# A change to a kernel

A Trainium2 kernel in Tile for eight cores. Each change is traced through the code before it is run; then its result is given, and at the end why.

## The inputs

From the reference program:

~~~python
kernel_name = 'mk_adaln_d1_jaxref_r4_e1bc7a'
_drawn_inputs = setup_float32
def setup_float32(seed: int=0):
    np.random.seed(seed)
    _w = jnp.asarray
    def _L0_attn_setup():
        import jax, jax.numpy as jnp
        import numpy as np
        B, S, HID = (4, 256, 256)
        H, D = (16, 64)
        NEG_INF = -10000000000.0
        def rope_alternate(inputs, position, min_timescale=1.0, max_timescale=10000.0):
            d = inputs.shape[-1]
            half = d // 2
            fraction = 2.0 * jnp.arange(half, dtype=jnp.float32) / d
            timescale = min_timescale * (max_timescale / min_timescale) ** fraction
            sinusoid = position[:, :, None, None] / timescale
            sin, cos = (jnp.sin(sinusoid), jnp.cos(sinusoid))
            first, second = jnp.split(inputs, 2, axis=-1)
            return jnp.concatenate([(first * cos - second * sin).astype(inputs.dtype), (second * cos + first * sin).astype(inputs.dtype)], axis=-1)
        key = jax.random.key(0)
        k1, k2, k3 = jax.random.split(key, 3)
        x = jax.random.normal(k1, (B, S, HID), dtype=jnp.float32)
        wqkv = jax.random.normal(k2, (HID, 3 * H * D), dtype=jnp.float32) * (1.0 / np.sqrt(HID))
        wo = jax.random.normal(k3, (H * D, HID), dtype=jnp.float32) * (1.0 / np.sqrt(H * D))
        return {'x': x, 'wqkv': wqkv, 'wo': wo}
    _L0_attn_in = _L0_attn_setup()
    def _L0_ffn_setup():
        import jax, jax.numpy as jnp
        import numpy as np
        NUM_EXPERTS = 8
        HIDDEN = 256
        FFN = 1024
        BATCH = 2
        SEQ = 512
        key = jax.random.key(0)
        k_x, k_g, k_u, k_d = jax.random.split(key, 4)
        scale_in = 1.0 / np.sqrt(HIDDEN)
        scale_mid = 1.0 / np.sqrt(FFN)
        return {'hidden_states': jax.random.normal(k_x, (BATCH, SEQ, HIDDEN), dtype=jnp.float32), 'Wg': jax.random.normal(k_g, (NUM_EXPERTS, HIDDEN, FFN), dtype=jnp.float32) * scale_in, 'Wu': jax.random.normal(k_u, (NUM_EXPERTS, HIDDEN, FFN), dtype=jnp.float32) * scale_in, 'Wd': jax.random.normal(k_d, (NUM_EXPERTS, FFN, HIDDEN), dtype=jnp.float32) * scale_mid}
    _L0_ffn_in = _L0_ffn_setup()
    _L0_c = _w((lambda *s: np.random.randn(*s).astype(np.float32) * 0.05)(8, 256))
    _L0_wmod = _w((lambda *s: np.random.randn(*s).astype(np.float32) * 0.05)(256, 6 * 256) * 256 ** (-0.5))
    _d = {'L0_attn_x': _L0_attn_in['x'], 'L0_attn_wqkv': _L0_attn_in['wqkv'], 'L0_attn_wo': _L0_attn_in['wo'], 'L0_ffn_Wg': _L0_ffn_in['Wg'], 'L0_ffn_Wu': _L0_ffn_in['Wu'], 'L0_ffn_Wd': _L0_ffn_in['Wd'], 'L0_c': _L0_c, 'L0_wmod': _L0_wmod}
    _x0 = _d['L0_attn_x']
    _d['L0_attn_x'] = jax.random.normal(jax.random.fold_in(jax.random.key(0), 1), (8, 512, 256), dtype=_x0.dtype)
    del _x0
    return _d
def setup_float32(seed=0):
    import zlib
    import numpy as np
    out = dict(_drawn_inputs(seed))
    spreads = {}
    factors = {}
    for name, (base, spread) in spreads.items():
        noise = np.random.default_rng([zlib.crc32(name.encode()), seed]).standard_normal(out[name].shape)
        drawn = base * np.exp(spread * noise) if base else spread * noise
        out[name] = jnp.asarray(drawn.astype(out[name].dtype))
    for name, factor in factors.items():
        out[name] = (out[name] * factor).astype(out[name].dtype)
    return out
def setup_inputs():
    return {k: jnp.asarray(v).astype(jnp.bfloat16) for k, v in setup_float32(0).items()}
~~~

## The kernel

This version passes the check below.

~~~python
import contextlib
import numpy as np
import ml_dtypes
import concourse.bass as bass
import concourse.tile as tile
from concourse import mybir
BF16 = mybir.dt.bfloat16
F32 = mybir.dt.float32
ALU = mybir.AluOpType
ACTF = mybir.ActivationFunctionType
P = 128
S = 512
NB = 4
HID = 256
KC = 2
H = 16
D = 64
FQ = H * D
E = 8
FFN = 1024
FT = FFN // P
EPS = 1e-5
def input_shard_spec():
    b = ("core_a", "core_b", "hbm")
    return {"L0_attn_x": (b, None, None), "L0_c": (b, None)}
def _rope_tables():
    half = D // 2
    fraction = 2.0 * np.arange(half, dtype=np.float64) / D
    timescale = 10000.0**fraction
    ang = np.arange(S, dtype=np.float64)[None, :] / timescale[:, None]
    cos, sin = np.cos(ang), np.sin(ang)
    ct = np.concatenate([cos] * 4, axis=0)
    st = np.concatenate([sin] * 4, axis=0)
    t = np.stack([ct, st, -st], axis=1).reshape(P, 3, 2, S // 2)
    return np.ascontiguousarray(t.transpose(0, 2, 1, 3)).reshape(P, 3 * S).astype(ml_dtypes.bfloat16)
class DstSplit:
    def __init__(self, halves):
        self.halves = halves
    def __getitem__(self, key):
        p, k, cols = key
        n = S // 2
        a = cols.start // n
        return self.halves[a][p, k, cols.start - a * n : cols.stop - a * n]
def kernel(tc, ins, outs):
    nc = tc.nc
    x_d, wqkv_d, wo_d = ins["L0_attn_x"], ins["L0_attn_wqkv"], ins["L0_attn_wo"]
    wg_d, wu_d, wd_d = ins["L0_ffn_Wg"], ins["L0_ffn_Wu"], ins["L0_ffn_Wd"]
    c_d, wmod_d = ins["L0_c"], ins["L0_wmod"]
    out = outs[0]
    rope_d = nc.inline_tensor(_rope_tables(), name="rope_tables")
    with contextlib.ExitStack() as stack:
        stack.enter_context(tc.manual_schedule())
        cp = stack.enter_context(tc.sbuf_pool(name="const", bufs=1))
        ps = stack.enter_context(tc.psum_pool(name="ps", bufs=1))
        def bank(tag, shape, dtype, bufs=1):
            return ps.tile(shape, dtype, name=tag, tag=tag, bufs=bufs)
        x_sb = cp.tile([P, NB, HID], BF16, name="x_sb")
        c_sb = cp.tile([P, KC], BF16, name="c_sb")
        wmod_sb = cp.tile([P, KC, 6 * HID], BF16, name="wmod_sb", tag="W6")
        wqkv_sb = cp.tile([P, KC, 3 * FQ], BF16, name="wqkv_sb", tag="W12")
        rope_sb = cp.tile([P, 2, 3, S // 2], BF16, name="rope_sb")
        wo_sb = cp.tile([P, FT, HID], BF16, name="wo_sb")
        def load_x(eng, hb):
            eng.dma_start(out=x_sb[:, 2 * hb : 2 * hb + 2], in_=x_d[0, hb * 256 : (hb + 1) * 256].rearrange("(i p) d -> p i d", p=P))
        def load_wmod(eng, lo, hi):
            eng.dma_start(out=wmod_sb[:, :, lo:hi], in_=wmod_d[:, lo:hi].rearrange("(k p) f -> p k f", p=P))
        def load_wqkv(eng, lo, hi):
            eng.dma_start(out=wqkv_sb[:, :, lo:hi], in_=wqkv_d[:, lo:hi].rearrange("(k p) f -> p k f", p=P))
        def load_rope(a):
            nc.sync.dma_start(out=rope_sb[:, a], in_=rope_d[:, a * 3 * S // 2 : (a + 1) * 3 * S // 2].rearrange("p (t s) -> p t s", t=3))
        load_x(nc.sync, 0)
        nc.scalar.dma_start(out=c_sb[:], in_=c_d[0].rearrange("(k p) -> p k", p=P))
        load_wmod(nc.sync, 0, 512)
        load_wqkv(nc.sync, FQ, FQ + S)
        load_wqkv(nc.sync, 0, S)
        load_rope(0)
        load_wqkv(nc.sync, FQ + S, 2 * FQ)
        load_wqkv(nc.sync, S, FQ)
        load_x(nc.sync, 1)
        load_wqkv(nc.sync, 2 * FQ, 3 * FQ)
        load_wmod(nc.sync, 512, 1536)
        load_rope(1)
        nc.sync.dma_start(out=wo_sb[:], in_=wo_d.rearrange("(k p) f -> p k f", p=P))
        wg_sb = [cp.tile([P, KC, FFN], BF16, name=f"wg{e}") for e in range(E)]
        wu_sb = [cp.tile([P, KC, FFN], BF16, name=f"wu{e}") for e in range(E)]
        wd_sb = [cp.tile([P, FT, HID], BF16, name=f"wd{e}") for e in range(E)]
        def load_expert(e, what):
            dst, src = ((wg_sb, wg_d), (wu_sb, wu_d), (wd_sb, wd_d))[what]
            nc.sync.dma_start(out=dst[e][:], in_=src[e].rearrange("(k p) f -> p k f", p=P))
        for what in range(3):
            load_expert(0, what)
        wsrc = cp.tile([P, S], BF16, name="wsrc", tag="M1")
        nc.vector.memset(wsrc[:], 0.0)
        ident = cp.tile([P, P], BF16, name="ident")
        nc.gpsimd.memset(ident[:], 0.0)
        nc.gpsimd.affine_select(out=ident[:], in_=ident[:], compare_op=ALU.not_equal, fill=1.0, base=0, pattern=[[-1, P]], channel_multiplier=1)
        mask = cp.tile([P, S], BF16, name="mask")
        nc.gpsimd.memset(mask[:], 0.0)
        nc.gpsimd.affine_select(out=mask[:, S - P : S], in_=mask[:, S - P : S], compare_op=ALU.is_ge, fill=-8e10, base=0, pattern=[[-1, P]], channel_multiplier=1)
        mhalf = cp.tile([P, NB], F32, name="mhalf")
        nc.gpsimd.memset(mhalf[:], -0.5)
        wk = stack.enter_context(tc.sbuf_pool(name="work", bufs=2))
        st = cp.tile([P, NB, 6], F32, name="st")
        mv = cp.tile([P, 2, NB, 2], F32, name="mv")
        rs = cp.tile([P, 2, NB], F32, name="rs")
        def layer_norm_T(src, blocks, dstT, which):
            layer_norm_stats(src, blocks, which)
            layer_norm_apply(src, blocks, dstT, which)
        def layer_norm_stats(src, blocks, which):
            b0, b1 = blocks[0], blocks[-1] + 1
            for b in blocks:
                sb = wk.tile([P, 6], F32, name="bst", tag="bst")
                nc.vector.bn_stats(sb[:], src[:, b, :])
                nc.vector.bn_aggr(mv[:, which, b, :], sb[:])
            nc.gpsimd.tensor_scalar(rs[:, which, b0:b1], in0=mv[:, which, b0:b1, 1], scalar1=EPS, scalar2=None, op0=ALU.add)
            nc.gpsimd.tensor_tensor(rs[:, which, b0:b1], in0=rs[:, which, b0:b1], in1=mhalf[:, b0:b1], op=ALU.pow)
        def layer_norm_x(src, b, which, tag="mx"):
            xn = wk.tile([P, HID], BF16, name="xn")
            nc.vector.tensor_scalar(xn[:], in0=src[:, b, :], scalar1=mv[:, which, b, 0:1], scalar2=rs[:, which, b : b + 1], op0=ALU.subtract, op1=ALU.mult)
            tp = bank(tag, [P, KC, P], BF16)
            for k in range(KC):
                nc.tensor.transpose(tp[:, k, :], xn[:, k * P : (k + 1) * P], ident[:])
            return tp
        def layer_norm_affine(tp, b, dstT, which):
            for k in range(KC):
                nc.scalar.activation(dstT[:, k, b * P : (b + 1) * P], tp[:, k, :], ACTF.Identity, scale=modT[which][:, 2 + k : 3 + k], bias=modT[which][:, k : k + 1])
        def layer_norm_apply(src, blocks, dstT, which):
            for b in blocks:
                layer_norm_affine(layer_norm_x(src, b, which), b, dstT, which)
        HS = S // 2
        qT = [cp.tile([P, H // 4, 2, HS], BF16, name=f"qT{a}") for a in range(2)]
        kT = [cp.tile([P, H // 4, 2, HS], BF16, name=f"kT{a}") for a in range(2)]
        v_sb = [cp.tile([P, H, D + 1], BF16, name=f"v{b}", tag=f"v{b}") for b in range(NB)]
        for b in range(NB):
            nc.gpsimd.memset(v_sb[b][:, :, D : D + 1], 1.0)
        hT = [cp.tile([P, KC, HS], BF16, name=f"hT{a}") for a in range(2)]
        h2T = [cp.tile([P, KC, HS], BF16, name=f"h2T{a}") for a in range(2)]
        x1 = [cp.tile([P, HID], F32, name=f"x1{b}") for b in range(NB)]
        def qk_unit(a, which, tg, dve_add=False):
            dst, base = ((kT[a], FQ), (qT[a], 0))[which]
            A = bank("g", [P, 2, HS], F32, 2)
            for s_ in range(2):
                c0 = base + (2 * tg + s_) * P
                for k in range(KC):
                    nc.tensor.matmul(A[:, s_, :], lhsT=wperm[:, k, c0 : c0 + P], rhs=hT[a][:, k, :], start=(k == 0), stop=(k == KC - 1))
            a_sb = wk.tile([P, 2, HS], BF16, name="a_sb", tag="hh", bufs=4)
            nc.scalar.copy(a_sb[:], A[:])
            t1 = wk.tile([P, 2, HS], BF16, name="t1", tag="s")
            t2 = wk.tile([P, 2, HS], BF16, name="t2", tag="u_sb")
            nc.vector.tensor_tensor(t1[:], in0=a_sb[:], in1=rope_sb[:, a, 0, :].unsqueeze(1).to_broadcast([P, 2, HS]), op=ALU.mult)
            nc.vector.tensor_tensor(t2[:], in0=a_sb[:], in1=rope_sb[:, a, 1:3, :], op=ALU.mult)
            (nc.vector if dve_add else nc.gpsimd).tensor_tensor(dst[:, tg, :, :], in0=t1[:], in1=t2[:, ::-1, :], op=ALU.add)
        def v_unit(b, hh):
            a = b // 2
            vp = bank("g", [P, S], F32, 2)
            for k in range(KC):
                nc.tensor.matmul(vp[:], lhsT=hT[a][:, k, (b % 2) * P : (b % 2 + 1) * P], rhs=wqkv_sb[:, k, 2 * FQ + hh * S : 2 * FQ + (hh + 1) * S], start=(k == 0), stop=(k == KC - 1))
            eng = nc.scalar.copy if (b + hh) % 2 else nc.vector.tensor_copy
            eng(v_sb[b][:, hh * 8 : (hh + 1) * 8, :D], vp[:].rearrange("p (h d) -> p h d", d=D))
        GH = 4
        class Attn:
            def __init__(self, i, wide):
                self.i, self.W = i, (i + 1) * P
                self.wide = wide
                self.nmax = wk.tile([P, H], F32, name="nmax")
                self.rc = wk.tile([P, H], F32, name="rc")
                self.cx = wk.tile([P, H, D], BF16, name="cx", bufs=1)
                self.lgs, self.mls, self.pTs = {}, {}, {}
                self.mxn = 0
            def mx(self, shape, dtype):
                self.mxn += 1
                return bank("acc" if self.wide and self.mxn % 2 else "mx", shape, dtype)
            def lg(self, p):
                i, W = self.i, self.W
                if self.wide and p % 2:
                    banks = [bank("u", [P, S], F32, 2) for _ in range(2)]
                else:
                    banks = [bank(f"lg{o}", [P, S], F32) for o in range(2)]
                tg, j0 = p // 2, (p % 2) * 2
                for half in range((i + 2) // 2):
                    c0, c1 = half * HS, min(W, (half + 1) * HS)
                    for s_ in range(2):
                        for o in range(2):
                            r0 = (j0 + o) * 32
                            nc.tensor.matmul(banks[o][:, c0:c1], lhsT=qT[i // 2][r0 : r0 + 32, tg, s_, (i % 2) * P : (i % 2 + 1) * P], rhs=kT[half][r0 : r0 + 32, tg, s_, : c1 - c0], start=(s_ == 0), stop=(s_ == 1), tile_position=(r0, 0))
                self.lgs[p] = banks
            def ttr(self, p):
                W = self.W
                for o, lg in enumerate(self.lgs.pop(p)):
                    h = 2 * p + o
                    ml = wk.tile([P, S], F32, name="ml")
                    nc.vector.tensor_tensor_reduce(out=ml[:, :W], in0=lg[:, :W], in1=mask[:, S - W : S], scale=-0.125, scalar=3.0e38, op0=ALU.add, op1=ALU.min, accum_out=self.nmax[:, h : h + 1])
                    self.mls[h] = ml
            def ex(self, p):
                i, W = self.i, self.W
                if p % 2 == 0:
                    self.pr = wk.tile([P, GH, W], BF16, name="pr", tag="pr")
                for o in range(2):
                    h = 2 * p + o
                    nc.scalar.activation(self.pr[:, h % GH, :], self.mls.pop(h)[:, :W], ACTF.Exp, scale=-1.0, bias=self.nmax[:, h : h + 1])
                if p % 2:
                    pT = wk.tile([P, GH * (i + 1), P], BF16, name="pT", tag="t" if self.wide and p % 4 == 1 else "pT")
                    nc.sync.dma_start_transpose(pT[:], self.pr[:].rearrange("p g w -> p (g w)"))
                    next_load(self, p)
                    self.pTs[p // 2] = pT
            def pv(self, g):
                i, pT = self.i, self.pTs.pop(g)
                cps = self.mx([P, GH, D + 1], F32)
                for j in range(GH):
                    h = g * GH + j
                    for kb in range(i + 1):
                        nc.tensor.matmul(cps[:, j, :], lhsT=pT[:, j * (i + 1) + kb, :], rhs=v_sb[kb][:, h, :], start=(kb == 0), stop=(kb == i))
                sl = slice(g * GH, (g + 1) * GH)
                nc.vector.reciprocal(self.rc[:, sl], cps[:, :, D])
                nc.vector.tensor_tensor(self.cx[:, sl, :], in0=cps[:, :, :D], in1=self.rc[:, sl].unsqueeze(2).to_broadcast([P, GH, D]), op=ALU.mult)
            def ctp(self):
                cxf = self.cx[:].rearrange("p h d -> p (h d)")
                ctp = self.mx([P, FT, P], BF16)
                for k in range(FT):
                    nc.tensor.transpose(ctp[:, k, :], cxf[:, k * P : (k + 1) * P], ident[:])
                self.cxT = wk.tile([P, FT, P], BF16, name="cxT", bufs=1)
                nc.scalar.copy(self.cxT[:, : FT // 2], ctp[:, : FT // 2])
                nc.scalar.copy(self.cxT[:, FT // 2 :], ctp[:, FT // 2 :])
            def wo(self):
                i = self.i
                wop = self.mx([P, HID], F32)
                for k in range(FT):
                    nc.tensor.matmul(wop[:], lhsT=self.cxT[:, k, :], rhs=wo_sb[:, k, :], start=(k == 0), stop=(k == FT - 1))
                tmp = wk.tile([P, HID], F32, name="tmp", tag="tmp", bufs=1)
                nc.vector.tensor_tensor(tmp[:], in0=wop[:], in1=gates[:, 0, :], op=ALU.mult)
                nc.vector.tensor_tensor(x1[i][:], in0=tmp[:], in1=x_sb[:, i, :], op=ALU.add)
                layer_norm_stats(X1(), [i], 1)
        class X1:
            def __getitem__(self, key):
                return x1[key[1]][:, :]
        LAG = 2
        class Ffn:
            def __init__(self, a, acc):
                self.a, self.acc = a, acc
                self.pairs = [(e, f) for e in range(E) for f in range(0, FT, 2)]
                self.hh = {}
            def up(self, n):
                e, f = self.pairs[n]
                g = bank("g", [P, 2, HS], F32, 2)
                u = bank("u", [P, 2, HS], F32, 2)
                for dstp, w in ((g, wg_sb[e]), (u, wu_sb[e])):
                    for j in range(2):
                        for k in range(KC):
                            nc.tensor.matmul(dstp[:, j, :], lhsT=w[:, k, (f + j) * P : (f + j + 1) * P], rhs=h2T[self.a][:, k, :], start=(k == 0), stop=(k == KC - 1))
                self.g, self.u = g, u
                self.t = wk.tile([P, 2, HS], F32, name="t")
                nc.scalar.activation(self.t[:], g[:], ACTF.Tanh, scale=0.5)
            def gate(self, n, pool_h):
                s = wk.tile([P, 2, HS], BF16, name="s")
                hh = wk.tile([P, 2, HS], BF16, name="hh", bufs=4)
                if pool_h:
                    u_sb = wk.tile([P, 2, HS], BF16, name="u_sb")
                    nc.scalar.copy(u_sb[:], self.u[:])
                nc.vector.scalar_tensor_tensor(s[:], in0=self.t[:], scalar=1.0, in1=self.g[:], op0=ALU.add, op1=ALU.mult)
                if pool_h:
                    nc.gpsimd.tensor_tensor(hh[:], in0=s[:], in1=u_sb[:], op=ALU.mult)
                else:
                    nc.vector.tensor_tensor(hh[:], in0=s[:], in1=self.u[:], op=ALU.mult)
                self.hh[n] = hh
            def down(self, n):
                if n < 0:
                    return
                e, f = self.pairs[n]
                hh = self.hh.pop(n)
                for j in range(2):
                    for b in range(2):
                        nc.tensor.matmul(self.acc[:, b, :], lhsT=hh[:, j, b * P : (b + 1) * P], rhs=wd_sb[e][:, f + j, :], start=(n == 0 and j == 0 and b == 0), stop=(n == len(self.pairs) - 1 and j == 1), skip_group_check=True)
        def finish(a, acc):
            mine = cp.tile([P, 2, HID], BF16, name=f"mine{a}", tag=f"M{a}")
            for b in range(2):
                tmp = wk.tile([P, HID], F32, name="tmp2", tag="tmp", bufs=1)
                nc.vector.tensor_tensor(tmp[:], in0=acc[:, b, :], in1=gates[:, 1, :], op=ALU.mult)
                nc.vector.tensor_tensor(mine[:, b, :], in0=tmp[:], in1=x1[2 * a + b][:], op=ALU.add)
            every = cp.tile([P, 8, 2 * HID], BF16, name=f"every{a}", tag=("W12", "W8")[a])
            with tc.collective(replica_groups=[list(range(8))], shared_outs=[every[:]], sems=1) as cc:
                (recv,) = cc.sems
                inc = cc.remote_dma_broadcast_einops(every[:], mine[:].rearrange("p b d -> p (b d)"), remote_sem=recv, repeat="R p f -> S p R f")
                cc.wait_inc(recv, inc, acquire=[every[:]])
            for r in range(8):
                nc.sync.dma_start(out=out[r, a * HS : (a + 1) * HS].rearrange("(i p) d -> p i d", p=P), in_=every[:, r, :].rearrange("p (i d) -> p i d", i=2))
        warm = bank("acc", [P, S], F32)
        def warm_up(n):
            for _ in range(n):
                nc.tensor.matmul(warm[:], lhsT=wsrc[:, :P], rhs=wsrc[:], start=True, stop=True)
        warm_up(8)
        layer_norm_stats(x_sb, [0, 1], 0)
        sc = cp.tile([P, KC], BF16, name="sc")
        scb = cp.tile([P, 2, KC, P], BF16, name="scb", tag="M0")
        modT = [cp.tile([P, 4], F32, name=f"modT{j}") for j in range(2)]
        gates = cp.tile([P, 2, HID], F32, name="gates")
        if True:
            th = wk.tile([P, KC], F32, name="th", bufs=1)
            nc.scalar.activation(th[:], c_sb[:], ACTF.Tanh, scale=0.5)
            tw = wk.tile([P, KC], F32, name="tw", bufs=1)
            nc.vector.scalar_tensor_tensor(tw[:], in0=th[:], scalar=1.0, in1=c_sb[:], op0=ALU.add, op1=ALU.mult)
            nc.vector.tensor_scalar(sc[:], in0=tw[:], scalar1=0.5, scalar2=None, op0=ALU.mult)
            lo = wk.tile([P, KC], F32, name="lo", bufs=1)
            nc.vector.scalar_tensor_tensor(lo[:], in0=tw[:], scalar=0.5, in1=sc[:], op0=ALU.mult, op1=ALU.subtract)
            nc.vector.tensor_copy(scb[:, 0], sc[:].unsqueeze(2).to_broadcast([P, KC, P]))
            nc.vector.tensor_copy(scb[:, 1], lo[:].unsqueeze(2).to_broadcast([P, KC, P]))
        def mod_columns(j0, vecs):
            mp = bank("mx", [P, 4], F32)
            for j, vec in enumerate(vecs):
                for hh in range(KC):
                    for k in range(KC):
                        nc.tensor.matmul(mp[:, 2 * j + hh : 2 * j + hh + 1], lhsT=wmod_sb[:, k, vec * HID + hh * P : vec * HID + hh * P + P], rhs=sc[:, k : k + 1], start=(k == 0), stop=(k == KC - 1))
            m = modT[j0 // 4]
            nc.vector.tensor_copy(m[:, 0:2], mp[:, 0:2])
            nc.vector.tensor_scalar(m[:, 2:4], in0=mp[:, 2:4], scalar1=1.0, scalar2=None, op0=ALU.add)
        tps = [layer_norm_x(x_sb, b, 0, f"lg{b}") for b in range(2)]
        mod_columns(0, (0, 1))
        warm_up(5)
        wperm = cp.tile([P, KC, 2 * FQ], BF16, name="wperm", tag="W8")
        def build_wperm(base, hf):
            c0 = base + hf * S
            for k in range(KC):
                src = wqkv_sb[:, k, c0 : c0 + S].rearrange("p (g j s c) -> p s g j c", g=2, j=4, s=2)
                dst = wperm[:, k, c0 : c0 + S].rearrange("p (g s j c) -> p s g j c", g=2, s=2, j=4)
                for s_ in range(2):
                    nc.vector.tensor_copy(dst[:, s_], src[:, s_])
        def gate_mm(j):
            vec = (2, 5)[j]
            gp = bank("g", [P, HID], F32, 2)
            for q in range(2):
                for k in range(KC):
                    nc.tensor.matmul(gp[:], lhsT=scb[:, q, k, :], rhs=wmod_sb[:, k, vec * HID : (vec + 1) * HID], start=(q == 0 and k == 0), stop=(q == 1 and k == KC - 1))
            nc.scalar.copy(gates[:, j, :], gp[:])
        def gate_fix(j):
            g_ = gates[:, j, :]
            sg = wk.tile([P, HID], F32, name="sg", tag="tmp", bufs=1)
            ab = wk.tile([P, HID], F32, name="ab", tag="cxT", bufs=1)
            nc.gpsimd.tensor_scalar(sg[:], in0=g_, scalar1=0.0, scalar2=2.0, op0=ALU.is_ge, op1=ALU.mult)
            nc.gpsimd.tensor_scalar(sg[:], in0=sg[:], scalar1=-1.0, scalar2=None, op0=ALU.add)
            nc.gpsimd.tensor_tensor(ab[:], in0=sg[:], in1=g_, op=ALU.mult)
            nc.gpsimd.tensor_scalar(ab[:], in0=ab[:], scalar1=0.25, scalar2=(1.0 if j == 0 else 0.5), op0=ALU.max, op1=ALU.mult)
            nc.gpsimd.tensor_tensor(g_, in0=sg[:], in1=ab[:], op=ALU.mult)
        loads = [(e, w) for e in range(1, E) for w in range(3)]
        def next_load(at, p):
            n = (1, 1, 2, 2)[at.i]
            if at.i == 1 and p > 3:
                n = 0
            for _ in range(n):
                if loads:
                    load_expert(*loads.pop(0))
        build_wperm(FQ, 0)
        build_wperm(0, 0)
        for b in range(2):
            layer_norm_affine(tps[b], b, DstSplit(hT), 0)
        K, Q = 0, 1
        qk_unit(0, K, 0, True)
        qk_unit(0, Q, 0)
        build_wperm(FQ, 1)
        build_wperm(0, 1)
        qk_unit(0, K, 1, True)
        qk_unit(0, Q, 1)
        qk_unit(0, K, 2, True)
        qk_unit(0, Q, 2)
        at0, at1 = Attn(0, True), Attn(1, True)
        seq = {}
        def at_idx(n, *fns):
            seq.setdefault(n, []).extend(fns)
        at_idx(0, lambda: qk_unit(0, K, 3, True))
        at_idx(1, lambda: qk_unit(0, Q, 3))
        at_idx(2, lambda: v_unit(0, 0), lambda: v_unit(0, 1))
        at_idx(3, lambda: v_unit(1, 0))
        at_idx(4, lambda: v_unit(1, 1), lambda: at0.pv(0))
        at_idx(5, lambda: mod_columns(4, (3, 4)), lambda: layer_norm_stats(x_sb, [2, 3], 0))
        at_idx(6, lambda: at0.pv(1), lambda: gate_mm(0), lambda: gate_fix(0))
        at_idx(8, lambda: at0.pv(2))
        at_idx(9, lambda: layer_norm_apply(x_sb, [2], DstSplit(hT), 0))
        at_idx(10, lambda: at0.pv(3))
        at_idx(11, at0.ctp, lambda: layer_norm_apply(x_sb, [3], DstSplit(hT), 0))
        at_idx(12, at0.wo)
        at_idx(13, lambda: at1.pv(0), lambda: qk_unit(1, K, 0))
        at_idx(14, lambda: layer_norm_apply(X1(), [0], DstSplit(h2T), 1))
        at_idx(15, lambda: at1.pv(1), lambda: qk_unit(1, Q, 0), lambda: qk_unit(1, K, 1))
        for n in range(16):
            at, p = (at0, at1)[n // 8], n % 8
            at.lg(p)
            at.ttr(p)
            at.ex(p)
            for fn in seq.get(n, []):
                fn()
        at1.pv(2)
        qk_unit(1, Q, 1)
        v_unit(2, 0)
        at1.pv(3)
        v_unit(2, 1)
        qk_unit(1, K, 2)
        at1.ctp()
        qk_unit(1, Q, 2)
        v_unit(3, 0)
        at1.wo()
        qk_unit(1, K, 3)
        v_unit(3, 1)
        layer_norm_apply(X1(), [1], DstSplit(h2T), 1)
        qk_unit(1, Q, 3)
        acc = bank("acc", [P, 2, HID], F32)
        fa = Ffn(0, acc)
        at2 = Attn(2, False)
        at3 = Attn(3, False)
        NP = len(fa.pairs)
        front, back = {}, {}
        def at_slot(d, n, fn):
            d.setdefault(n, []).append(fn)
        steps = []
        for at in (at2, at3):
            for p in range(8):
                steps.append((at, p))
        for m, (at, p) in enumerate(steps):
            n = int(m * 26 / 16)
            at_slot(back, n, lambda at=at, p=p: (at.lg(p), at.ttr(p)))
            at_slot(front, n + 1, lambda at=at, p=p: at.ex(p))
            if p % 2:
                at_slot(back, n + 4, lambda at=at, p=p: at.pv(p // 2))
            if p == 7:
                at_slot(back, n + 5, at.ctp)
                at_slot(back, n + 6, at.wo)
        at_slot(back, 25, lambda: layer_norm_apply(X1(), [2], DstSplit(h2T), 1))
        for n in range(NP):
            fa.up(n)
            for fn in front.pop(n, []):
                fn()
            fa.gate(n, n % 4 != 3)
            fa.down(n - LAG)
            for fn in back.pop(n, []):
                fn()
        for n in range(NP - LAG, NP):
            fa.down(n)
        for d in (front, back):
            for n in sorted(d):
                for fn in d[n]:
                    fn()
        layer_norm_apply(X1(), [3], DstSplit(h2T), 1)
        acc_a, acc = acc, bank("lg0", [P, 2, HID], F32)
        fb = Ffn(1, acc)
        gate_mm(1)
        gate_fix(1)
        for n in range(NP):
            fb.up(n)
            fb.gate(n, False)
            fb.down(n - LAG)
            if n == 6:
                finish(0, acc_a)
        for n in range(NP - LAG, NP):
            fb.down(n)
        finish(1, acc)
~~~

## The check

Each version is built for the chip and then run in the instruction-level simulator with its race detector on. The run must end, and the outputs must be finite and agree with the reference within bounds. A version can fail by a data race, a semaphore race, a deadlock, NaN or inf, wrong values, a read of memory that it has not written, or a refusal by the build. The simulator fills memory that was never written with NaN and refuses most reads of bytes that still belong to an earlier tile. Tile gives a tile its slot at its first write; tiles of one tag take their slots in the order in which the code first writes them, while other ready work may be reordered; a deadlock over slots is found when the kernel is built.

## Change 1, to the kernel above

~~~diff
--- before.py
+++ after.py
@@ -145,11 +145,13 @@
                     nc.tensor.matmul(A[:, s_, :], lhsT=wperm[:, k, c0 : c0 + P], rhs=hT[a][:, k, :], start=(k == 0), stop=(k == KC - 1))
             a_sb = wk.tile([P, 2, HS], BF16, name="a_sb", tag="hh", bufs=4)
             nc.scalar.copy(a_sb[:], A[:])
-            t1 = wk.tile([P, 2, HS], BF16, name="t1", tag="s")
-            t2 = wk.tile([P, 2, HS], BF16, name="t2", tag="u_sb")
-            nc.vector.tensor_tensor(t1[:], in0=a_sb[:], in1=rope_sb[:, a, 0, :].unsqueeze(1).to_broadcast([P, 2, HS]), op=ALU.mult)
-            nc.vector.tensor_tensor(t2[:], in0=a_sb[:], in1=rope_sb[:, a, 1:3, :], op=ALU.mult)
-            (nc.vector if dve_add else nc.gpsimd).tensor_tensor(dst[:, tg, :, :], in0=t1[:], in1=t2[:, ::-1, :], op=ALU.add)
+            def rope():
+                t1 = wk.tile([P, 2, HS], BF16, name="t1", tag="s")
+                t2 = wk.tile([P, 2, HS], BF16, name="t2", tag="u_sb")
+                nc.vector.tensor_tensor(t1[:], in0=a_sb[:], in1=rope_sb[:, a, 0, :].unsqueeze(1).to_broadcast([P, 2, HS]), op=ALU.mult)
+                nc.vector.tensor_tensor(t2[:], in0=a_sb[:], in1=rope_sb[:, a, 1:3, :], op=ALU.mult)
+                (nc.vector if dve_add else nc.gpsimd).tensor_tensor(dst[:, tg, :, :], in0=t1[:], in1=t2[:, ::-1, :], op=ALU.add)
+            return rope
         def v_unit(b, hh):
             a = b // 2
             vp = bank("g", [P, S], F32, 2)
@@ -165,7 +167,7 @@
                 self.nmax = wk.tile([P, H], F32, name="nmax")
                 self.rc = wk.tile([P, H], F32, name="rc")
                 self.cx = wk.tile([P, H, D], BF16, name="cx", bufs=1)
-                self.lgs, self.mls, self.pTs = {}, {}, {}
+                self.lgs, self.mls, self.pTs, self.cps = {}, {}, {}, {}
                 self.mxn = 0
             def mx(self, shape, dtype):
                 self.mxn += 1
@@ -186,11 +188,15 @@
                 self.lgs[p] = banks
             def ttr(self, p):
                 W = self.W
+                if self.wide:
+                    pair = wk.tile([P, 2, HS], F32, name="mlp", tag="ml")
+                    tiles = [pair[:, o, :] for o in range(2)]
+                else:
+                    tiles = [wk.tile([P, S], F32, name="ml", tag="ml") for o in range(2)]
                 for o, lg in enumerate(self.lgs.pop(p)):
                     h = 2 * p + o
-                    ml = wk.tile([P, S], F32, name="ml")
-                    nc.vector.tensor_tensor_reduce(out=ml[:, :W], in0=lg[:, :W], in1=mask[:, S - W : S], scale=-0.125, scalar=3.0e38, op0=ALU.add, op1=ALU.min, accum_out=self.nmax[:, h : h + 1])
-                    self.mls[h] = ml
+                    nc.vector.tensor_tensor_reduce(out=tiles[o][:, :W], in0=lg[:, :W], in1=mask[:, S - W : S], scale=-0.125, scalar=3.0e38, op0=ALU.add, op1=ALU.min, accum_out=self.nmax[:, h : h + 1])
+                    self.mls[h] = tiles[o]
             def ex(self, p):
                 i, W = self.i, self.W
                 if p % 2 == 0:
@@ -210,6 +216,9 @@
                     h = g * GH + j
                     for kb in range(i + 1):
                         nc.tensor.matmul(cps[:, j, :], lhsT=pT[:, j * (i + 1) + kb, :], rhs=v_sb[kb][:, h, :], start=(kb == 0), stop=(kb == i))
+                self.cps[g] = cps
+            def cxn(self, g):
+                cps = self.cps.pop(g)
                 sl = slice(g * GH, (g + 1) * GH)
                 nc.vector.reciprocal(self.rc[:, sl], cps[:, :, D])
                 nc.vector.tensor_tensor(self.cx[:, sl, :], in0=cps[:, :, :D], in1=self.rc[:, sl].unsqueeze(2).to_broadcast([P, GH, D]), op=ALU.mult)
@@ -226,6 +235,9 @@
                 wop = self.mx([P, HID], F32)
                 for k in range(FT):
                     nc.tensor.matmul(wop[:], lhsT=self.cxT[:, k, :], rhs=wo_sb[:, k, :], start=(k == 0), stop=(k == FT - 1))
+                self.wop = wop
+            def res(self):
+                i, wop = self.i, self.wop
                 tmp = wk.tile([P, HID], F32, name="tmp", tag="tmp", bufs=1)
                 nc.vector.tensor_tensor(tmp[:], in0=wop[:], in1=gates[:, 0, :], op=ALU.mult)
                 nc.vector.tensor_tensor(x1[i][:], in0=tmp[:], in1=x_sb[:, i, :], op=ALU.add)
@@ -316,13 +328,13 @@
         mod_columns(0, (0, 1))
         warm_up(5)
         wperm = cp.tile([P, KC, 2 * FQ], BF16, name="wperm", tag="W8")
-        def build_wperm(base, hf):
+        def build_wperm(base, hf, eng):
             c0 = base + hf * S
             for k in range(KC):
                 src = wqkv_sb[:, k, c0 : c0 + S].rearrange("p (g j s c) -> p s g j c", g=2, j=4, s=2)
                 dst = wperm[:, k, c0 : c0 + S].rearrange("p (g s j c) -> p s g j c", g=2, s=2, j=4)
                 for s_ in range(2):
-                    nc.vector.tensor_copy(dst[:, s_], src[:, s_])
+                    eng.tensor_copy(dst[:, s_], src[:, s_])
         def gate_mm(j):
             vec = (2, 5)[j]
             gp = bank("g", [P, HID], F32, 2)
@@ -347,59 +359,88 @@
             for _ in range(n):
                 if loads:
                     load_expert(*loads.pop(0))
-        build_wperm(FQ, 0)
-        build_wperm(0, 0)
+        build_wperm(FQ, 0, nc.vector)
+        build_wperm(0, 0, nc.vector)
+        build_wperm(FQ, 1, nc.gpsimd)
+        build_wperm(0, 1, nc.gpsimd)
         for b in range(2):
             layer_norm_affine(tps[b], b, DstSplit(hT), 0)
         K, Q = 0, 1
-        qk_unit(0, K, 0, True)
-        qk_unit(0, Q, 0)
-        build_wperm(FQ, 1)
-        build_wperm(0, 1)
-        qk_unit(0, K, 1, True)
-        qk_unit(0, Q, 1)
-        qk_unit(0, K, 2, True)
-        qk_unit(0, Q, 2)
+        pend = []
+        def unit(a, which, tg, dve_add=False):
+            pend.append(qk_unit(a, which, tg, dve_add))
+        def flush(n=1):
+            for _ in range(n):
+                if pend:
+                    pend.pop(0)()
         at0, at1 = Attn(0, True), Attn(1, True)
+        ats = [(at0, p) for p in range(8)] + [(at1, p) for p in range(8)]
+        def lg_idx(n):
+            if n < 16:
+                ats[n][0].lg(ats[n][1])
+        unit(0, K, 0, True)
+        unit(0, Q, 0, True)
+        flush()
+        unit(0, K, 1)
+        flush()
+        unit(0, Q, 1)
+        flush()
+        lg_idx(0)
+        unit(0, K, 2, True)
+        flush()
+        lg_idx(1)
+        unit(0, Q, 2)
         seq = {}
         def at_idx(n, *fns):
             seq.setdefault(n, []).extend(fns)
-        at_idx(0, lambda: qk_unit(0, K, 3, True))
-        at_idx(1, lambda: qk_unit(0, Q, 3))
-        at_idx(2, lambda: v_unit(0, 0), lambda: v_unit(0, 1))
-        at_idx(3, lambda: v_unit(1, 0))
-        at_idx(4, lambda: v_unit(1, 1), lambda: at0.pv(0))
-        at_idx(5, lambda: mod_columns(4, (3, 4)), lambda: layer_norm_stats(x_sb, [2, 3], 0))
-        at_idx(6, lambda: at0.pv(1), lambda: gate_mm(0), lambda: gate_fix(0))
-        at_idx(8, lambda: at0.pv(2))
-        at_idx(9, lambda: layer_norm_apply(x_sb, [2], DstSplit(hT), 0))
-        at_idx(10, lambda: at0.pv(3))
-        at_idx(11, at0.ctp, lambda: layer_norm_apply(x_sb, [3], DstSplit(hT), 0))
-        at_idx(12, at0.wo)
-        at_idx(13, lambda: at1.pv(0), lambda: qk_unit(1, K, 0))
-        at_idx(14, lambda: layer_norm_apply(X1(), [0], DstSplit(h2T), 1))
-        at_idx(15, lambda: at1.pv(1), lambda: qk_unit(1, Q, 0), lambda: qk_unit(1, K, 1))
+        at_idx(0, lambda: unit(0, K, 3, True), flush)
+        at_idx(1, lambda: unit(0, Q, 3), flush)
+        at_idx(2, lambda: v_unit(0, 0), flush)
+        at_idx(3, lambda: v_unit(0, 1), flush)
+        at_idx(4, lambda: v_unit(1, 0))
+        at_idx(5, lambda: v_unit(1, 1), lambda: at0.pv(0), lambda: layer_norm_stats(x_sb, [2, 3], 0))
+        at_idx(6, lambda: at0.cxn(0), lambda: gate_mm(0), lambda: gate_fix(0))
+        at_idx(7, lambda: at0.pv(1), lambda: mod_columns(4, (3, 4)))
+        at_idx(8, lambda: at0.cxn(1))
+        at_idx(9, lambda: at0.pv(2), lambda: layer_norm_apply(x_sb, [2], DstSplit(hT), 0))
+        at_idx(10, lambda: at0.cxn(2))
+        at_idx(11, lambda: at0.pv(3), lambda: layer_norm_apply(x_sb, [3], DstSplit(hT), 0))
+        at_idx(12, lambda: at0.cxn(3), lambda: unit(1, K, 0))
+        at_idx(13, lambda: at0.ctp(), lambda: at1.pv(0), flush)
+        at_idx(14, lambda: at0.wo(), lambda: at1.cxn(0), lambda: unit(1, Q, 0))
+        at_idx(15, lambda: at0.res(), lambda: at1.pv(1), flush)
         for n in range(16):
-            at, p = (at0, at1)[n // 8], n % 8
-            at.lg(p)
+            at, p = ats[n]
             at.ttr(p)
+            lg_idx(n + 2)
             at.ex(p)
             for fn in seq.get(n, []):
                 fn()
+        at1.cxn(1)
+        unit(1, K, 1)
+        layer_norm_apply(X1(), [0], DstSplit(h2T), 1)
+        unit(1, Q, 1)
+        flush()
         at1.pv(2)
-        qk_unit(1, Q, 1)
         v_unit(2, 0)
+        flush()
+        at1.cxn(2)
+        unit(1, K, 2)
+        v_unit(2, 1)
         at1.pv(3)
-        v_unit(2, 1)
-        qk_unit(1, K, 2)
+        at1.cxn(3)
+        unit(1, Q, 2)
         at1.ctp()
-        qk_unit(1, Q, 2)
+        flush()
         v_unit(3, 0)
         at1.wo()
-        qk_unit(1, K, 3)
+        at1.res()
+        unit(1, K, 3)
+        flush()
         v_unit(3, 1)
         layer_norm_apply(X1(), [1], DstSplit(h2T), 1)
-        qk_unit(1, Q, 3)
+        unit(1, Q, 3)
+        flush(2)
         acc = bank("acc", [P, 2, HID], F32)
         fa = Ffn(0, acc)
         at2 = Attn(2, False)
@@ -417,10 +458,10 @@
             at_slot(back, n, lambda at=at, p=p: (at.lg(p), at.ttr(p)))
             at_slot(front, n + 1, lambda at=at, p=p: at.ex(p))
             if p % 2:
-                at_slot(back, n + 4, lambda at=at, p=p: at.pv(p // 2))
+                at_slot(back, n + 4, lambda at=at, p=p: (at.pv(p // 2), at.cxn(p // 2)))
             if p == 7:
                 at_slot(back, n + 5, at.ctp)
-                at_slot(back, n + 6, at.wo)
+                at_slot(back, n + 6, lambda at=at: (at.wo(), at.res()))
         at_slot(back, 25, lambda: layer_norm_apply(X1(), [2], DstSplit(h2T), 1))
         for n in range(NP):
             fa.up(n)
~~~

### Trace

1. The diff, hunk by hunk.
 - `qk_unit`: issues matmuls and the `a_sb` copy; the three rope instructions become a returned closure (tags `s`, `u_sb`).
 - `Attn.__init__`: adds dict `cps`.
 - `ttr`: wide heads share one `[P, 2, HS]` F32 tile of tag `ml`; otherwise two `[P, S]` tiles.
 - `pv`/`cxn`: matmuls into `cps` are split from the vector reads of it (banks `mx`/`acc`).
 - `wo`/`res`: split the same way.
 - `build_wperm`: takes an engine; the second halves go to `nc.gpsimd`.
 - Main sequence: `pend`, `unit`, `flush`, `lg_idx`, a new `seq`, `lg` two steps ahead, a new tail.
 - FFN slots: `pv` followed at once by `cxn`, `wo` by `res`.

2. Do ropes reach qT/kT before `lg` reads them? Prologue flushes: K0, Q0, K1, then `lg_idx(0)`, Q1, `lg_idx(1)`. Both of those use tg 0, already written. Trip 0 issues `lg(2)` with tg 1, after K1 and Q1, then flushes K2. Trip 1 flushes Q2. Trip 2 issues `lg(4)`, tg 2: written. Trips 2 and 3 flush K3 and Q3; trip 4 issues `lg(6)`, tg 3: written. Half 1: units K0 (12), Q0 (14), K1, Q1, K2, Q2, K3, Q3 are flushed by trip 13 through the final `flush(2)`, all before at2's first `lg`. Every read follows its writer.

3. Slots of `a_sb`. At most two closures are pending when another unit is called, so at most three `hh` tiles are live against `bufs=4`. `t1` and `t2` are written and read inside one closure. Closed.

4. Score banks. In the wide form, even p uses `lg0`, `lg1`; odd p uses the two `u` slots. `lg(n+2)` has n's parity and follows `at.ttr(p)` of n in the loop. `lg(0)` needs `lg0`/`lg1` free of `tps`, whose readers, `layer_norm_affine(tps[b], ...)`, come earlier. No bank is requested ahead of its reader.

5. The `ml` pair. W is 128 or 256 and HS is 256, so `tiles[o][:, :W]` stays inside its half. The tile holds 2 KiB per partition, as before. Two slots: trip n needs the pair of n-2, read by `ex` of n-2. Closed. In the non-wide form the two tiles are named before either write, but slots come at first write.

6. GpSimd `tensor_copy` has SBUF source and destination, which are legal there; the Trainium skill's PSUM page forbids only PSUM operands. tg 2 and 3 of wperm are columns 512 to 1023 of each base, written by these copies before units K2 and Q2 read them in code order. Closed.

7. Tag `mx`/`acc` in `Attn.mx`, wide: odd `mxn` gives `acc`, even gives `mx`. For at0: pv0 `acc`, pv1 `mx`, pv2 `acc`, pv3 `mx`, ctp `acc`, wo `mx`. at1 has the same pattern. Each tag has one slot (`bufs=1`), and the split leaves a slot held from `pv` to `cxn`. Does something else ask for that slot in between?

8. `acc`: pv0 at 5, cxn0 at 6; pv2 at 9, cxn2 at 10; ctp at 13 with its scalar copies, then at1.pv0 at 13, at1.cxn0 at 14; at1.pv2, cxn2, then at1.ctp. No request lies inside a held interval.

9. `mx`, trip 7: `at_idx(7, lambda: at0.pv(1), lambda: mod_columns(4, (3, 4)))`. pv1 takes the `mx` slot (mxn = 2). `mod_columns` then does `mp = bank("mx", [P, 4], F32)` and its first matmul needs that same slot. The slot is free only after the last reader of pv1's `cps`, which is `cxn(1)`, placed by `at_idx(8, lambda: at0.cxn(1))`.
 In code order VectorE gets: `nc.vector.tensor_copy(m[:, 0:2], mp[:, 0:2])` and the `tensor_scalar` of `mod_columns` (trip 7), then `ttr` of trip 8, then the `reciprocal` and multiply of `cxn(1)`.
 The copy waits for the mod matmuls on TensorE; those wait for the slot; the slot waits for `cxn(1)`, queued behind the copy on the same engine. The Trainium skill's TensorE page describes VectorE as a strict FIFO, so the chain closes on itself: copy, matmul, release, `cxn(1)`, copy.

10. Could a reordering open it? `cxn(1)` does not read modT, so a scheduler free to move it ahead of the copy would break the cycle. The kernel enters `tc.manual_schedule()`, whose definition is left out; its name and the hand-placed code point to code order. This is the one uncertainty. Tag order itself (pv1 before mp) is fixed.

11. The other overlap, trip 11: pv3 takes `mx`, then `layer_norm_apply(x_sb, [3], ...)` takes `mx` before `cxn(3)` at trip 12. VectorE there issues only `xn`, which does not read `tp`. The readers of `tp` are scalar activations. `cxn(3)` waits behind `ttr(12)`, whose `lg(12)` was issued at trip 10 and whose `ml` slot was freed by `ex` of trip 10. TensorE waits at the transposes and ScalarE at the affine, while VectorE proceeds to `cxn(3)` and frees the bank. This overlap resolves even in code order, unlike trip 7.

12. Rest of `mx`: wo of at0 at 14, res at 15, then at1.pv1 in 15; `at1.cxn(1)` precedes `layer_norm_apply(X1(), [0], ...)`; at1.pv3 is followed by cxn3, and at1.wo by res before the next layer norm. Sound.

13. Other reuse. `cx` (one buffer): at0.ctp at 13, at1.cxn0 at 14. `cxT` is shared with `ab` of `gate_fix` at 6, before ctp. pT tags: at1's `t` and `pT` tiles at trips 9, 11, 13, 15 reuse slots released by at0.pv at 5, 7, 9, 11. hT[1] is complete at 11 before `unit(1, K, 0)` at 12. v blocks 0 and 1 are written by trip 5, before at1.pv0 at 13. The tail writes v 2 and 3 before at2. In the FFN slots `cxn` and `res` follow at once, as before.

14. Weighing. Values, initialization, operand legality and bank order hold at the other places traced. The single `mx` slot at trips 7 and 8 forms a cycle between VectorE and TensorE that is certain in code order, with no finite wait to escape it. Only a scheduler lifting `cxn(1)` over the mod copies would avoid it. The forecast is a deadlock, found at the build's slot check or as a hang.

Verdict before the run: it deadlocks (chance of passing: 15 in 100).

### Result

The version deadlocked.

~~~text
concourse.bass_interp.DeadlockException: Deadlock detected!
Tile mx_533 (needed by I-534, InstMatmult from kernel.py::323) is waiting for a slot of tag 'mx' (without tag= or offset=, a tile's tag is its name) of pool 'ps' (bufs=1); all of that tag's slots are held by mx_528.
If the tiles on a line above must be live at the same time, raise bufs= for their tag or give some of them another tag.
Core 0, ins I-535, InstMatmult from kernel.py::323 deadlocked waiting for instruction I-534, InstMatmult from kernel.py::323 to start in instruction I-535
Core 0, ins I-536, InstMatmult from kernel.py::323 deadlocked waiting for instruction I-535, InstMatmult from kernel.py::323 to start in instruction I-536
Core 0, ins I-540, InstMatmult from kernel.py::323 deadlocked waiting for instruction I-535, InstMatmult from kernels/tile_own_9
~~~

## Trying a fix

Step 9 found it: `kernel.py::323` is the matmul of `mod_columns`, mx_533 its `mp`, and mx_528, by that order, pv(1)'s `cps`. This patch lets `cxn` precede the next `mx` request. Trip 11 requests early too, though step 11 shows it resolving; both requests move behind their `cxn`.

~~~diff
--- before.py
+++ after.py
@@ -401,10 +401,10 @@
         at_idx(5, lambda: v_unit(1, 1), lambda: at0.pv(0), lambda: layer_norm_stats(x_sb, [2, 3], 0))
         at_idx(6, lambda: at0.cxn(0), lambda: gate_mm(0), lambda: gate_fix(0))
-        at_idx(7, lambda: at0.pv(1), lambda: mod_columns(4, (3, 4)))
-        at_idx(8, lambda: at0.cxn(1))
+        at_idx(7, lambda: at0.pv(1))
+        at_idx(8, lambda: at0.cxn(1), lambda: mod_columns(4, (3, 4)))
         at_idx(9, lambda: at0.pv(2), lambda: layer_norm_apply(x_sb, [2], DstSplit(hT), 0))
         at_idx(10, lambda: at0.cxn(2))
-        at_idx(11, lambda: at0.pv(3), lambda: layer_norm_apply(x_sb, [3], DstSplit(hT), 0))
-        at_idx(12, lambda: at0.cxn(3), lambda: unit(1, K, 0))
+        at_idx(11, lambda: at0.pv(3))
+        at_idx(12, lambda: at0.cxn(3), lambda: layer_norm_apply(x_sb, [3], DstSplit(hT), 0), lambda: unit(1, K, 0))
         at_idx(13, lambda: at0.ctp(), lambda: at1.pv(0), flush)
         at_idx(14, lambda: at0.wo(), lambda: at1.cxn(0), lambda: unit(1, Q, 0))
~~~

Both held intervals of `mx` now end in code order before the next request. `modT[1]` is written at trip 8, well before the layer norm of `x1`; `hT[1]` is complete at trip 12 before `unit(1, K, 0)` reads it. No tile or byte is added. The remaining risk is a second fault, hidden so far, in the early score banks or the GpSimd copies; the traced slot orders speak against one. Chance of passing: 88 in 100.

The patched version passed the check.

The run confirms that the version passes with both requests moved, though the patched version was not run on a chip. The patch cures the fault. The trip 11 hunk was not tested alone and, by step 11, adds more order than needed: it also puts the `xn` instruction of `layer_norm_apply(x_sb, [3], ...)`, which needs no `mx` slot, behind `cxn(3)`. By the same reasoning, placing `mod_columns` before `at0.pv(1)` in trip 7 would also clear the cycle; that was not run.

## Why change 1 failed

The rule comes from `bufs=1` of tag `mx` in pool `ps`, as the message prints it: the slot passes on only after the last reader of the tile that holds it, so nothing that this reader waits for, through its data or through its engine's queue, may depend on the next tile of the tag. The message names the slot and the waiting matmuls; the VectorE half of the cycle is read from the code. In the passing kernel the reciprocal and multiply stood inside `pv`, ahead of any later request, and `mod_columns` ran at trip 5.

On a chip. The build stops while the instructions are being ordered, so no program exists and nothing reaches a chip.

On a chip. The build stops while the instructions are being ordered, so no program exists and nothing reaches a chip.

The trace in hindsight. Step 9 decided it, and it holds. Step 10 rested on the left-out definition of `tc.manual_schedule()`; the result settles its doubt, since no reordering lifted `cxn(1)` clear. Recounted and right: in step 7 the alternation (pv1 is `mxn` 2, wo is 6), in step 3 at most three live `a_sb` tiles, in step 13 the pT releases at trips 5, 7, 9 and 11. The overlap of step 11 (pv3, then the layer norm on `mx`) was judged harmless. No run tested that: the failing version stopped on the earlier cycle, and in the patched version the layer norm follows `cxn(3)`, so the overlap is gone.

To carry over. When a change moves the last reads of a tile away from its writes, list every request for its tag in between that finds all slots held. Then follow what the delayed reads wait for, through data, slots and in-order queues: if any of it depends on the waiting request, the slots deadlock. Here the requester's own consumer sat ahead of the delayed reads on VectorE.
